# A change to a kernel

A Trainium2 kernel in raw Bass. Each change is traced through the code before it is run; then its result is given, and at the end why.

## The inputs

The reference program's inputs, by name, type and shape:

~~~text
x: float32 [2, 384, 128, 128]
L0_conv_w_qkv: float32 [1152, 384]
L0_conv_w_dw: float32 [1152, 1, 3, 3]
L0_conv_w_proj: float32 [384, 384]
L0_conv_temperature: float32 [8, 1, 1]
L0_conv_a1: float32 [1]
L0_conv_a2: float32 [1]
L0_conv_a3: float32 [1]
L0_conv_a4: float32 [1]
L1_conv_fft_filter: float32 [384, 8, 5]
L1_conv_w_in: float32 [384, 384]
L1_conv_w_dw: float32 [384, 1, 3, 3]
L1_conv_w_out: float32 [384, 192]
~~~

## The kernel

This version passes the check below. Parts that the changes do not touch are left out, as marked.

~~~python
from contextlib import ExitStack
import numpy as np
import concourse.bass as bass
from concourse import mybir
F32 = mybir.dt.float32
F32R = mybir.dt.float32r
ALU = mybir.AluOpType
ACT = mybir.ActivationFunctionType
AX_X = mybir.AxisListType.X
P = 128
B = 2
CH = 384
T = CH // P
W = 128
HEADS = 8
HC = CH // HEADS
PAIRS = HEADS // 2
SLOT = 64
R = 8
CW = R * W
HALF = CW // 2
UR, UW = R + 2, W + 2
QT = 3 * CH // P
KT = 2 * CH // P
GROUP = 12
BLK = P // R
NBLK = W // BLK
GN_EPS = 1e-5
TOPK = [HC // 2, HC * 2 // 3, HC * 3 // 4, HC * 4 // 5]
LOWEST = -3.0e38
FIRST_TAP = 4
DVE_TAPS = [0, 1, 2, 3, 5, 6, 7, 8]
def after(engine, semaphore, value):
    if not isinstance(value, int) or value > 0:
        engine.wait_ge(semaphore, value)
def end_waits(engine, passed):
    engine.sem_inc(passed, 1)
def over_chunks(engine, chunks, body, alone=1):
# ... lines 39 to 70 left out
def norm_coefficients(nc, ctx, name, partials, group_avg, psum, out):
    def sem(what):
        return ctx.enter_context(nc.semaphore(f"{name}_{what}"))
    step, avg_in, avg_out, dev_in, dev_out, root = (
        sem(w) for w in ("step", "avg_in", "avg_out", "dev_in", "dev_out", "root"))
    own = ctx.enter_context(nc.sbuf_tensor(f"{name}_own", [P, B, 2], F32))
    dev = ctx.enter_context(nc.sbuf_tensor(f"{name}_dev", [P, B], F32))
    var = ctx.enter_context(nc.sbuf_tensor(f"{name}_var", [P, B], F32))
    std = ctx.enter_context(nc.sbuf_tensor(f"{name}_std", [P, B], F32))
    tmp = ctx.enter_context(nc.sbuf_tensor(f"{name}_tmp", [P, B], F32))
    def vector(dve):
# ... lines 82 to 105 left out
        then_wait(nc.vector.tensor_scalar(out[:, :, 2], var[:], -1.0, None, ALU.mult))
    def tensor(pe):
        pe.wait_ge(avg_in, 1)
        nc.tensor.matmul(psum[:, 0:2 * B], group_avg[:], own[:].rearrange("p b s -> p (b s)"),
                         start=True, stop=True).then_inc(avg_out, 1)
        pe.wait_ge(dev_in, 1)
        nc.tensor.matmul(psum[:, 8:8 + B], group_avg[:], dev[:], start=True, stop=True).then_inc(dev_out, 1)
    def scalar(act):
        act.wait_ge(root, 1)
        nc.scalar.activation(dev[:], var[:], ACT.Sqrt).then_inc(root, 1)
    return vector, tensor, scalar
def two_layers(nc, x, wqkv, wdw0, wproj, temperature, a1, a2, a3, a4, filt, win, wdw1, wout,
               identity_in, group_in, forward_in, inverse_in, spread_in, out):
    H = x.shape[2]
    C = H // R
    xv, ov = (a.rearrange("b (p t) h w -> b p t (h w)", t=T) for a in (x, out))
    v_d = nc.dram_tensor("v_scratch", [B, T, P, (H + R) * W], F32).ap()
    x1_d = nc.dram_tensor("x1_scratch", [B, P, T, H * W], F32).ap()
    gram_d = nc.dram_tensor("gram_scratch", [B, PAIRS, 2 * HC, 2 * HC], F32).ap()
    norm_d = nc.dram_tensor("norm_scratch", [B, KT * P], F32).ap()
    mix_d = nc.dram_tensor("mix_scratch", [B, CH, CH], F32).ap()
    with ExitStack() as whole:
        def keep(name, shape):
            return whole.enter_context(nc.sbuf_tensor(name, shape, F32))
        banks = whole.enter_context(nc.psum_tensor("banks", [P, 8, 512], F32))
# ... lines 131 to 135 left out
        with ExitStack() as ctx:
            def sb(name, shape):
                return ctx.enter_context(nc.sbuf_tensor(name, shape, F32))
            def sem(name):
                return ctx.enter_context(nc.semaphore(name))
            PIECES = C // 2
# ... lines 142 to 145 left out
            block = ctx.enter_context(nc.Block())
            vector, tensor, scalar = norm_coefficients(nc, ctx, "gn0", partials, group_avg,
                                                       banks[:, 0, :], gn0)
            @block.sync
            def _(sp):
                sp.dma_start(group_avg[:], group_in).then_inc(consts_loaded, 16)
                sp.dma_start(identity[:], identity_in).then_inc(consts_loaded, 16)
                for b in range(B):
                    def load(c, s):
                        after(sp, st_used, b * PIECES + c - 1)
                        end_waits(sp, passed)
                        sp.dma_start(xs[:, s], xv[b][:, :, bass.ds(c * (2 * CW), 2 * CW)]).then_inc(st_loaded[s], 16)
                    over_chunks(sp, PIECES, load)
                sp.wait_ge(consts_loaded, 32)
            @block.vector
            def _(dve):
                for b in range(B):
                    def stats(c, s):
                        dve.wait_ge(st_loaded[s], (c - s + b * PIECES) * 8 + 16)
                        for t in range(T):
                            for h in range(4):
                                last = nc.vector.bn_stats(
                                    partials[:, b, bass.ds(c * (T * 24) + (t * 4 + h) * 6, 6)],
                                    xs[:, s, t, h * HALF:(h + 1) * HALF])
                        last.then_inc(st_used, 1)
                    over_chunks(dve, PIECES, stats)
                dve.wait_ge(st_used, B * PIECES)
                vector(dve)
            @block.tensor
            def _(pe):
                pe.wait_ge(consts_loaded, 32)
                tensor(pe)
            @block.scalar
            def _(act):
                scalar(act)
        with ExitStack() as ctx:
            def sb(name, shape, dtype=F32):
                return ctx.enter_context(nc.sbuf_tensor(name, shape, dtype))
            def sem(name):
                return ctx.enter_context(nc.semaphore(name))
            ORDER = [6, 0, 3, 7, 1, 4, 8, 2, 5]
            LEAD, POOLED, TURNED = 6, [7, 8], [0, 3, 1, 4, 2, 5]
            STEPS = 2 * QT
            NC = C + 1
            CHAIN = len(DVE_TAPS)
            EARLY = 2
            LATE = CHAIN - EARLY - 1
            POOL_TAPS = len(DVE_TAPS)
            PRODUCTS = 4
            PIECES = [(0, R // 2), (R // 2, R)]
            LEAD_AT = [2, 3, 4, 6, 7, 8, 9, 10]
            TURN_AT = {11: (0, 0, 0), 12: (0, 1, 0), 14: (1, 0, 0), 15: (1, 1, 0), 17: (2, 0, 0), 0: (2, 1, 1),
                       2: (3, 0, 1), 3: (3, 1, 1), 5: (4, 0, 1), 6: (4, 1, 1), 8: (5, 0, 1), 9: (5, 1, 1)}
            GRAM_AT = {17: (0, 0), 5: (1, 1), 11: (2, 1), 12: (3, 1)}
            GRAM_ADDED_AT = 3
            CENTRE_AT = {4: (0, 0), 7: (1, 0), 10: (2, 0), 13: (3, 0), 16: (4, 0), 1: (5, 1)}
            POOL_CENTRE_AT = {9: (0, 0), 0: (1, 1)}
            PRODUCT_AT = {10 + i: (0, i, 0) for i in range(8)} | {1 + i: (1, i, 1) for i in range(8)}
            HIGH_AT = [9, 10, 11]
            EDGE_ORDER = [6, 0, 3, 1, 4, 2, 5, 7, 8]
# ... lines 206 to 250 left out
            def first_chunk(c):
                return isinstance(c, int) and c == 0
# ... lines 253 to 267 left out
            def _(sp):
                sp.dma_start(wq_raw, wqkv.rearrange("(p t) o -> p t o", t=T)).then_inc(weights_loaded, 16)
                sp.dma_start(taps[:], wdw0.rearrange("(t p) k -> p t k", p=P)).then_inc(weights_loaded, 16)
                def load(b, c):
                    after(sp, xn_ready, (b * C + c) * T)
                    end_waits(sp, passed)
                    sp.dma_start(xs[:], xv[b][:, :, bass.ds(c * CW, CW)]).then_inc(x_loaded, 16)
                load(0, 0)
                for b in range(B):
                    def carry(c, t):
                        end_waits(sp, passed)
                        sp.dma_start(u[:, t, 0:2, 1:1 + W], u[:, t, R:UR, 1:1 + W]).then_inc(carried[t], 16)
                    def store(c, i, source):
                        n = 1 if tail(c) else R
                        end_waits(sp, passed)
                        sp.dma_start(v_d[b, i][:, bass.ds(c * CW, n * W)], source[:, 0:n * W]).then_inc(v_stored[i], 16)
                    def carry_turned(c, d):
                        sp.wait_ge(y_ready, (b * NC + c) * KT + d + 1)
                        carry(c, TURNED[d])
                    def finish_pooled(c, e):
                        sp.wait_ge(pooled, ((b * NC + c) * 2 + e + 1) * POOL_TAPS)
                        if not tail(c):
                            carry(c, POOLED[e])
                        store(c, 1 + e, pool_y[:, e])
                    def finish_lead(c):
                        sp.wait_ge(lead_ready, (b * NC + c + 1) * R)
                        if not tail(c):
                            carry(c, LEAD)
                        sp.wait_ge(lead_kept, (b * NC + c + 1) * R)
                        store(c, 0, lead_y)
                    def chunk(c, s):
                        new = following(b, c)
                        if new:
                            load(*new)
                        if not first_chunk(c):
                            for d in (3, 4, 5):
                                carry_turned(c - 1, d)
                            finish_pooled(c - 1, 1)
                        carry_turned(c, 0)
                        carry_turned(c, 1)
                        finish_lead(c)
                        carry_turned(c, 2)
                        finish_pooled(c, 0)
                    over_chunks(sp, C, chunk)
                    for d in (3, 4, 5):
                        carry_turned(C - 1, d)
                    finish_pooled(C - 1, 1)
                    finish_lead(C)
                    for e in range(2):
                        finish_pooled(C, e)
                for i in range(T):
                    sp.wait_ge(v_stored[i], B * NC * 16)
            @block.tensor
            def _(pe):
                pe.wait_ge(split, 3)
                for b in range(B):
                    def project(c, s, j):
                        m = (b * C + c) * STEPS + j
                        t, h = ORDER[j // 2], j % 2
                        after(pe, u_written, m - 1)
                        for k in range(T):
                            for i, (w, xp) in enumerate(((w_high, x_high), (w_low, x_high), (w_high, x_low))):
                                last = nc.tensor.matmul(up[h], w[:, k, t * P:(t + 1) * P],
                                                        xp[:, s, k, h * HALF:(h + 1) * HALF],
                                                        start=(k == 0 and i == 0), stop=(k == T - 1 and i == 2))
                        last.then_inc(up_ready, 1)
                    def convolve_lead(c, r):
# ... lines 335 to 342 left out
                        for tap in range(9):
                            last = nc.tensor.matmul(lead_ps, lead_diag[:, tap, :],
                                                    u[:, LEAD, r + tap // 3, tap % 3:tap % 3 + W],
                                                    start=(tap == 0), stop=(tap == 8))
                        last.then_inc(lead_ready, R if tail(c) else 1)
                    def turn(c, d, i):
# ... lines 349 to 352 left out
                        for r in range(r0, r1):
                            at = r - PIECES[i][0]
                            last = nc.tensor.transpose(turned[:, at * P:(at + 1) * P], y[:, d % 2, r * W:(r + 1) * W],
                                                       identity[:])
                        last.then_inc(turned_ready, len(PIECES) if tail(c) else 1)
                    def multiply_gram(c, p, lead_rows):
# ... lines 359 to 366 left out
                        for r in range(r0, r1):
                            last = nc.tensor.matmul(gram_ps[:, left], qkT[:, r, left], qkT[:, r, right],
                                                    start=(r == r0), stop=(r == r1 - 1))
                        last.then_inc(gram_ready, 1)
# ... lines 371 to 401 left out
            def _(act):
# ... lines 403 to 410 left out
                for b in range(B):
# ... lines 412 to 421 left out
                    def wait_window(c, t):
                        if tail(c):
                            act.wait_ge(edges, b * 2 * QT + 1 + EDGE_ORDER.index(t))
                        else:
                            act.wait_ge(u_written, (b * C + c) * STEPS + 2 * ORDER.index(t) + 2)
                    def tap_product(to, c, t, tap):
                        r0, r1 = rows_of_chunk(c)
                        if t in POOLED and not tail(c):
                            r0 = 0
                        return nc.scalar.activation(image(to, r0, r1), shifted(t, tap, r0, r1), ACT.Copy,
                                                    scale=taps[:, t, tap:tap + 1])
                    def centre(c, d):
# ... lines 434 to 510 left out
                    for d in range(KT):
# ... lines 512 to 517 left out
                        if d + 2 < KT:
                            centre(C, d + 2)
            @block.gpsimd
            def _(pool):
                nc.gpsimd.memset(u[:], 0.0).then_inc(cleared, 1)
                nc.gpsimd.memset(gram[:], 0.0).then_inc(cleared, 1)
                def split_low(b, c, s):
                    for k in range(T):
                        pool.wait_ge(high_ready, (b * C + c) * T + k + 1)
                        nc.gpsimd.tensor_tensor(x_low[:, s, k], xs[:, k], x_high[:, s, k].bitcast(F32),
                                                ALU.subtract).then_inc(xn_ready, 1)
                split_low(0, 0, 0)
                for b in range(B):
                    def convolve(c, e):
                        m = (b * NC + c) * 2 + e
                        r1 = 1 if tail(c) else R
                        to = pool_y[:, e, 0:r1 * W]
                        pool.wait_ge(pool_centred, m + 1)
                        for i in range(POOL_TAPS):
                            pool.wait_ge(products, m * POOL_TAPS + i + 1)
                            after(pool, pooled, m * POOL_TAPS + i)
                            nc.gpsimd.tensor_tensor(to, to, product[:, i % PRODUCTS, 0:r1 * W], ALU.add).then_inc(pooled, 1)
                    def clear_below(t):
                        pool.wait_ge(carried[t], (b + 1) * C * 16)
                        nc.gpsimd.memset(u[:, t, 2, 1:1 + W], 0.0).then_inc(edges, 1)
                    def chunk(c, s):
                        if not first_chunk(c):
                            convolve(c - 1, 1)
                        if following(b, c):
                            split_low(*following(b, c), 1 - s)
                        convolve(c, 0)
                    over_chunks(pool, C, chunk)
                    for t in EDGE_ORDER[:4]:
                        clear_below(t)
                    convolve(C - 1, 1)
                    for t in EDGE_ORDER[4:]:
                        clear_below(t)
                    for e in range(2):
                        convolve(C, e)
                    if b + 1 < B:
                        for t in EDGE_ORDER:
                            if t == LEAD:
                                pool.wait_ge(lead_ready, (b + 1) * NC * R)
                            elif t in POOLED:
                                pool.wait_ge(pooled, (b + 1) * NC * 2 * POOL_TAPS)
                            else:
                                pool.wait_ge(y_ready, (b * NC + C) * KT + TURNED.index(t) + 1)
                            nc.gpsimd.memset(u[:, t, 0:2, 1:1 + W], 0.0).then_inc(edges, 1)
            @block.vector
            def _(dve):
# ... lines 568 to 574 left out
                def normalise(b, c):
                    dve.wait_ge(x_loaded, (b * C + c + 1) * 16)
                    nc.vector.tensor_scalar(xs[:], xs[:], gn0[:, b, 0:1], gn0[:, b, 1:2],
                                            ALU.subtract, ALU.mult).then_inc(normalised, 1)
# ... lines 579 to 584 left out
                def add_tap(b, c, d, k):
# ... lines 586 to 592 left out
                    else:
                        dve.wait_ge(late_taps, n * LATE + k - EARLY)
                    to, done = acc[d % 2], early_taps if k < EARLY else late_taps
                    if k == CHAIN - 1:
                        after(dve, squared, n - 1)
                        after(dve, turned_ready, (n - 1) * len(PIECES))
                        to, done = y[:, d % 2], y_ready
                    nc.vector.scalar_tensor_tensor(image(to, r0, r1), shifted(t, tap, r0, r1), taps[:, t, tap:tap + 1],
                                                   image(acc[d % 2], r0, r1), ALU.mult, ALU.add).then_inc(done, 1)
                dve.wait_ge(cleared, 2)
# ... lines 603 to 621 left out
        with ExitStack() as ctx:
            def sb(name, shape):
                return ctx.enter_context(nc.sbuf_tensor(name, shape, F32))
            def sem(name):
                return ctx.enter_context(nc.semaphore(name))
            NB = B * PAIRS
# ... lines 628 to 654 left out
            def _(sp):
                with nc.allow_non_contiguous_dma(reason="tables of a few hundred numbers"):
                    wpv = wproj.rearrange("(p s i) o -> s i p o", s=2, i=HC)
                    tv = temperature.rearrange("(p s) a b -> s (a b) p", s=2)
                    sp.wait_ge(t_zeroed, 1)
                    for s in range(2):
                        sp.dma_start(wp[s * SLOT:s * SLOT + HC], wpv[s]).then_inc(t_loaded, 16)
                        sp.dma_start(temp[s * SLOT:(s + 1) * SLOT], tv[s].to_broadcast([SLOT, PAIRS])).then_inc(t_loaded, 16)
                    for i, a in enumerate((a1, a2, a3, a4)):
                        sp.dma_start(gains[:, i:i + 1], a.rearrange("(a b) -> a b", a=1).to_broadcast([P, 1])).then_inc(t_loaded, 16)
                    for b in range(B):
                        sp.dma_start(gram_d[b].rearrange("r i j -> i r j"),
                                     gram[0:2 * HC, b, :].rearrange("p (r j) -> p r j", r=PAIRS)).then_inc(t_moved, 16)
                    sp.wait_ge(t_norm, 1)
                    for b in range(B):
                        sp.dma_start(norm_d[b].rearrange("(t p) -> p t", p=P), rn[:, b * KT:(b + 1) * KT]).then_inc(t_back, 16)
                    sp.wait_ge(t_back, 16 * B)
                    sp.wait_ge(t_moved, 16 * B)
                    for n in range(NB):
                        for s in range(2):
                            own = slice(s * HC, (s + 1) * HC)
                            sp.dma_start(qk[s * SLOT:s * SLOT + HC, n, :], gram_d[n // PAIRS, n % PAIRS][own, own]
                                         ).then_inc(t_moved, 16)
                    for b in range(B):
                        nq = norm_d[b, 0:CH].rearrange("(p s i) -> s i p", s=2, i=HC)
                        nk = norm_d[b, CH:2 * CH].rearrange("(a p s i) -> s a p i", a=1, s=2, i=HC)
                        for s in range(2):
                            sp.dma_start(qn[s * SLOT:s * SLOT + HC, b, :], nq[s]).then_inc(t_back, 16)
                            sp.dma_start(kn[s * SLOT:(s + 1) * SLOT, b], nk[s].to_broadcast([SLOT, PAIRS, HC])).then_inc(t_back, 16)
                for n in range(NB):
                    b, p = n // PAIRS, n % PAIRS
                    sp.wait_ge(t_mt_kept, n + 1)
                    for s in range(2):
                        row = (2 * p + s) * HC
                        sp.dma_start(mix_d[b, row:row + HC, :], mt[s * SLOT:s * SLOT + HC, n, :]).then_inc(t_stored, 16)
                sp.wait_ge(t_stored, 16 * 2 * NB)
            @block.scalar
            def _(act):
                act.wait_ge(t_root, 1)
                nc.scalar.activation(nt0[:], ssq[:], ACT.Sqrt).then_inc(t_root, 1)
                act.wait_ge(t_exp, 1)
                for n in range(NB):
                    last = nc.scalar.activation(expd[:, n, :], logits[:, n, :], ACT.Exp, bias=lowered[:, n:n + 1])
                last.then_inc(t_exp, 1)
                for n in range(NB):
                    act.wait_ge(t_mt, n + 1)
                    nc.scalar.copy(mt[:, n, :], banks[:, n, 0:CH]).then_inc(t_mt_kept, 1)
            @block.tensor
            def _(pe):
                pe.wait_ge(t_diag, 1)
                pe.wait_ge(t_loaded, 16 * 8)
                for n in range(NB):
                    nc.tensor.matmul(banks[:, n, 0:CH], diag[:, n, :], wp[:, n % PAIRS, :],
                                     start=True, stop=True).then_inc(t_mt, 1)
            @block.vector
# ... lines 710 to 761 left out
        with ExitStack() as ctx:
            def sb(name, shape, dtype=F32):
                return ctx.enter_context(nc.sbuf_tensor(name, shape, dtype))
            def sem(name):
                return ctx.enter_context(nc.semaphore(name))
# ... lines 767 to 781 left out
            block = ctx.enter_context(nc.Block())
            vector, tensor, scalar = norm_coefficients(nc, ctx, "gn1", partials, group_avg,
                                                       banks[:, 7, :], gn1)
            @block.sync
            def _(sp):
                for b in range(B):
                    sp.dma_start(mix[:, b], mix_d[b].rearrange("(k p) o -> p k o", p=P)).then_inc(mix_loaded, 16)
                def load_v(b, c, s):
                    after(sp, v_split, (b * C + c - 1) * T)
                    end_waits(sp, passed)
                    sp.dma_start(vs[:, s], v_d[b].rearrange("t p n -> p t n")[:, :, bass.ds(c * CW + W, CW)]
                                 ).then_inc(v_loaded[s], 16)
                load_v(0, 0, 0)
                for b in range(B):
                    def load(c, s):
                        i = b * C + c
                        if not (isinstance(c, int) and c == C - 1):
                            load_v(b, c + 1, 1 - s)
                        elif b + 1 < B:
                            load_v(b + 1, 0, 0)
                        after(sp, counted, (i - 1) * T)
                        end_waits(sp, passed)
                        after(sp, x1_stored[s], (b * C + c - s) * 8)
                        end_waits(sp, passed)
                        sp.dma_start(xs[:, s], xv[b][:, :, bass.ds(c * CW, CW)]).then_inc(x_loaded[s], 16)
                    over_chunks(sp, C, load)
            @block.tensor
            def _(pe):
                pe.wait_ge(mix_split, 2)
                for b in range(B):
                    def chunk(c, s):
                        pe.wait_ge(v_split, (b * C + c + 1) * T)
                        for m in range(T):
                            i = (b * C + c) * T + m
                            after(pe, x1_ready, i - 1)
                            for h in range(2):
                                for k in range(T):
                                    for j, (w, v) in enumerate(((mix_high, v_high), (mix_low, v_high), (mix_high, v_low))):
                                        last = nc.tensor.matmul(
                                            up[(s * T + m) % 2][:, h * HALF:(h + 1) * HALF],
                                            w[:, b, k, m * P:(m + 1) * P], v[:, s, k, h * HALF:(h + 1) * HALF],
                                            start=(k == 0 and j == 0), stop=(k == T - 1 and j == 2))
                            last.then_inc(mixed_ready, 1)
                    over_chunks(pe, C, chunk)
                tensor(pe)
            @block.scalar
            def _(act):
                for b in range(B):
                    def store(c, s):
                        act.wait_ge(x1_ready, (b * C + c + 1) * T)
                        end_waits(act, passed)
                        act.dma_start(x1_d[b][:, :, bass.ds(c * CW, CW)], xs[:, s]).then_inc(x1_stored[s], 16)
                    over_chunks(act, C, store)
                for s in range(2):
                    act.wait_ge(x1_stored[s], B * C * 8)
                scalar(act)
            @block.gpsimd
            def _(pool):
                for b in range(B):
                    def split_low(c, s):
                        i = b * C + c
                        pool.wait_ge(high_ready, i + 1)
                        after(pool, mixed_ready, (i - 1) * T)
                        for k in range(T):
                            nc.gpsimd.tensor_tensor(v_low[:, s, k], vs[:, s, k], v_high[:, s, k].bitcast(F32),
                                                    ALU.subtract).then_inc(v_split, 1)
                    over_chunks(pool, C, split_low)
            @block.vector
            def _(dve):
                dve.wait_ge(mix_loaded, 16 * B)
                nc.vector.tensor_copy(mix_high[:], mix[:]).then_inc(mix_split, 1)
                dve.wait_ge(mix_split, 1)
                nc.vector.tensor_tensor(mix_low[:], mix[:], mix_high[:].bitcast(F32), ALU.subtract).then_inc(mix_split, 1)
                def split_high(b, c, s):
                    i = b * C + c
                    dve.wait_ge(v_loaded[s], (i - s) * 8 + 16)
                    after(dve, mixed_ready, (i - 1) * T)
                    nc.vector.tensor_copy(v_high[:, s], vs[:, s]).then_inc(high_ready, 1)
                split_high(0, 0, 0)
                for b in range(B):
                    def chunk(c, s):
                        if not (isinstance(c, int) and c == C - 1):
                            split_high(b, c + 1, 1 - s)
                        elif b + 1 < B:
                            split_high(b + 1, 0, 0)
                        dve.wait_ge(x_loaded[s], (b * C + c - s) * 8 + 16)
                        for m in range(T):
                            i = (b * C + c) * T + m
                            dve.wait_ge(mixed_ready, i + 1)
                            nc.vector.tensor_tensor(xs[:, s, m, :], up[(s * T + m) % 2], xs[:, s, m, :],
                                                    ALU.add).then_inc(x1_ready, 1)
                            dve.wait_ge(x1_ready, i + 1)
                            for h in range(2):
                                last = nc.vector.bn_stats(
                                    partials[:, b, bass.ds(c * (T * 12) + (m * 2 + h) * 6, 6)],
                                    xs[:, s, m, h * HALF:(h + 1) * HALF])
                            last.then_inc(counted, 1)
                    over_chunks(dve, C, chunk)
                dve.wait_ge(counted, B * C * T)
                vector(dve)
        with ExitStack() as ctx:
            def sb(name, shape, dtype=F32):
                return ctx.enter_context(nc.sbuf_tensor(name, shape, dtype))
            def sem(name):
                return ctx.enter_context(nc.semaphore(name))
            NC = C + 1
            H2 = CH // 2
            REST = H2 - P
            CHAIN = len(DVE_TAPS)
            PRODUCTS = 4
            OUTS = 2 * T
            POOLED, CONVOLVED = 0, [2, 1]
            COEF_LAG, INV_LAG = 2, 4
            CENTRE_AT = {4: (0, 1), 7: (1, 1)}
            POOL_CENTRE_AT = 4
            PRODUCT_AT = {4: (0, 1, 1), 5: (1, 3, 1), 6: (3, 4, 1), 7: (4, 5, 1), 0: (5, 6, 2), 1: (6, 7, 2), 2: (7, 8, 2)}
            NORMALISE_AT, HIGH_AT = {0: 0, 2: 1, 3: 2}, {1: 0, 3: 1, 6: 2}
            GELU_REST_AT, ASIDE_AT, GELU_AT, GATE_AT = 0, 1, 3, 4
            TAPS_AT = {5: (0, 0, 3, 1), 6: (0, 3, 6, 1), 7: (0, 6, 8, 1), 0: (1, 0, 2, 2), 1: (1, 2, 4, 2), 2: (1, 4, 6, 2),
                       3: (1, 6, 8, 2)}
            OUT_AT = {5: (0, 2), 6: (1, 2), 7: (2, 2), 0: (3, 3), 1: (4, 3), 2: (5, 3)}
            SUM_AT = {6: (0, 2), 7: (1, 2), 0: (2, 3), 1: (3, 3), 2: (4, 3), 3: (5, 3)}
            wi_high, wi_low = sb("wi_high", [P, T, CH], F32R), sb("wi_low", [P, T, CH], F32R)
            wo = sb("wo", [P, 2, CH])
            taps = sb("taps1", [P, T, 9])
            forward, inverse = sb("forward", [P, P]), sb("inverse", [P, P])
            half_filter = sb("half_filter", [R * (R // 2 + 1), CH])
            spread = sb("spread", [R * (R // 2 + 1), P])
            filt_sb = sb("filt_sb", [P, CH])
            xw = sb("f_xw", [P, T, CW])
            x_high, x_low = sb("f_high", [P, 2, T, CW], F32R), sb("f_low", [P, 2, T, CW], F32R)
            xr = sb("f_xr", [P, 2, T, CW])
            pixels = sb("pixels", [P, 2, CH])
            spectra = sb("spectra", [P, 2, CH])
            u = sb("f_u", [P, 2, T, UR, UW])
            wi_raw = sb("wi_raw", [P, T, CH])
            y = sb("f_y", [P, 2, 2, CW])
            product = sb("f_product", [P, PRODUCTS, CW])
            aside = sb("aside", [REST, CW])
            s1_ps = [banks[:, i, 0:CH] for i in (0, 1)]
            coef_ps, inv_ps = banks[:, 2, 0:CH], banks[:, 3, 0:CH]
            acc = banks[:, 4:6, :].rearrange("p a n -> p (a n)")
            out_ps = [banks[:, i, :] for i in (6, 7)]
            f_weights, filter_ready, f_cleared = sem("f_weights"), sem("f_filter"), sem("f_cleared")
            passed = sem("f_passed")
            wi_split = sem("f_wi_split")
            x_loaded = sem("f_x")
            r_loaded = [sem("f_r0"), sem("f_r1")]
            o_stored = [sem("f_o0"), sem("f_o1")]
            normalised = sem("f_normalised")
            high_ready = sem("f_high_ready")
            xn_ready = sem("f_xn_ready")
            s1_ready = sem("f_s1")
            pixels_kept = sem("f_pixels")
            coef_ready = sem("f_coef")
            filtered = sem("f_filtered")
            inv_ready = sem("f_inv")
            u_written = sem("f_u_written")
            window_ready = sem("f_window")
            centred = sem("f_centred")
            tapped = sem("f_tapped")
            pool_centred = sem("f_pool_centred")
            products = sem("f_products")
            pooled = sem("f_pooled")
            gelu_done = sem("f_gelu")
            rest_done = sem("f_rest")
            freed = sem("f_freed")
            gated = sem("f_gated")
            out_ready = sem("f_out")
            summed = sem("f_summed")
            block = ctx.enter_context(nc.Block())
            def over_slots(engine, body):
                for b in range(B):
                    for k in range(4):
                        body(b, k, k % 2)
                    with engine.Fori(2, (C - 2) // 2) as pair:
                        for odd in (0, 1):
                            body(b, 2 * pair + odd, odd)
                    for k in range(C - 2, NC):
                        body(b, k, k % 2)
                for k in range(4):
                    body(B, k, k % 2)
            def chunk_at(b, k, back):
                if not isinstance(k, int):
                    return b, k - back
                b, c = (b, k - back) if k >= back else (b - 1, k - back + NC)
                return (b, c) if 0 <= b < B else None
            def transformed(b, k, j=0):
                if not isinstance(k, int):
                    return True
                return b < B and (k < C if j >= 0 else 1 <= k <= C)
            def following(b, c):
                if not isinstance(c, int) or c < C - 1:
                    return b, c + 1
                return (b + 1, 0) if b + 1 < B else None
            def tail(c):
                return isinstance(c, int) and c == C
            def first_chunk(c):
                return isinstance(c, int) and c == 0
            def height(c):
                return 1 if tail(c) else R
            def place(b, odd, back):
                return (b + odd + back) % 2
            def shifted(t, s, tap, rows):
                dy, dx = tap // 3, tap % 3
                return u[:, s, t, dy:dy + rows, dx:dx + W]
            def rows_of(ap, rows):
                return ap[:, 0:rows * W].rearrange("p (r w) -> p r w", w=W)
            def blocked(ap):
                return ap.rearrange("p (r j w) -> p r j w", r=R, w=BLK)
            def in_blocks(ap):
                return ap.rearrange("p (j r w) -> p r j w", r=R, w=BLK)
            @block.sync
            def _(sp):
                loads = [(wi_raw[:], win.rearrange("(p t) o -> p t o", t=T)), (wo[:, 0, :], wout[0:P]),
                         (wo[0:REST, 1, :], wout[P:H2]), (taps[:], wdw1.rearrange("(t p) k -> p t k", p=P)),
                         (forward[:], forward_in), (inverse[:], inverse_in),
                         (half_filter[:], filt), (spread[:], spread_in)]
                for to, source in loads:
                    sp.dma_start(to, source).then_inc(f_weights, 16)
                sp.wait_ge(f_cleared, 2)
                def load(b, c):
                    after(sp, xn_ready, (b * C + c) * T)
                    end_waits(sp, passed)
                    sp.dma_start(xw[:], x1_d[b][:, :, bass.ds(c * CW, CW)]).then_inc(x_loaded, 16)
                load(0, 0)
                load(0, 1)
                def slot(b, k, odd):
                    done = chunk_at(b, k, 3)
                    if done:
                        pb, c = done
                        g, s = pb * NC + c, place(b, odd, 3)
                        sp.wait_ge(summed, (g + 1) * OUTS)
                        end_waits(sp, passed)
                        if first_chunk(c):
                            sp.dma_start(ov[pb][:, :, 0:CW - W], xr[:, s, :, W:]).then_inc(o_stored[s], 16)
                        else:
                            sp.dma_start(ov[pb][:, :, bass.ds(c * CW - W, height(c) * W)],
                                         xr[:, s, :, 0:height(c) * W]).then_inc(o_stored[s], 16)
                    before = chunk_at(b, k, 1)
                    if before:
                        pb, c = before
                        g, s = pb * NC + c, place(b, odd, 1)
                        after(sp, o_stored[s], (g - s) * 8)
                        end_waits(sp, passed)
                        if first_chunk(c):
                            sp.dma_start(xr[:, s, :, W:], x1_d[pb][:, :, 0:CW - W]).then_inc(r_loaded[s], 16)
                        else:
                            sp.dma_start(xr[:, s, :, 0:height(c) * W],
                                         x1_d[pb][:, :, bass.ds(c * CW - W, height(c) * W)]).then_inc(r_loaded[s], 16)
                    if transformed(b, k):
                        new = following(b, k)
                        new = new and following(*new)
                        if new:
                            load(*new)
                over_slots(sp, slot)
                for s in range(2):
                    sp.wait_ge(o_stored[s], (B * NC - s + 1) // 2 * 16)
            @block.tensor
            def _(pe):
                pe.wait_ge(f_weights, 16 * 8)
                nc.tensor.matmul(banks[:, 7, 0:CH], spread[:], half_filter[:], start=True, stop=True).then_inc(filter_ready, 1)
                pe.wait_ge(filter_ready, 2)
                pe.wait_ge(wi_split, 2)
                def project(b, k, odd, j):
                    q = (b * C + k) * NBLK + j
                    if j == 0:
                        pe.wait_ge(xn_ready, (b * C + k + 1) * T)
                    after(pe, pixels_kept, q - 1)
                    for t in range(T):
                        for i, (xp, w) in enumerate(((x_high, wi_high), (x_low, wi_high), (x_high, wi_low))):
                            last = nc.tensor.matmul(s1_ps[j % 2], xp[:, odd, t, j * P:(j + 1) * P], w[:, t, :],
                                                    start=(t == 0 and i == 0), stop=(t == T - 1 and i == 2))
                    last.then_inc(s1_ready, 1)
                def transform(b, k, j):
                    p = (b * C + k) * NBLK + j
                    pe.wait_ge(pixels_kept, p + 1)
                    after(pe, filtered, p)
                    nc.tensor.matmul(coef_ps, forward[:], pixels[:, j % 2, :], start=True, stop=True).then_inc(coef_ready, 1)
                def transform_back(b, k, j):
                    p = (b * C + k) * NBLK + j
                    pe.wait_ge(filtered, p + 1)
                    after(pe, u_written, p)
                    for t in range(T):
                        last = nc.tensor.matmul(inv_ps[:, t * P:(t + 1) * P], spectra[:, j % 2, t * P:(t + 1) * P],
                                                inverse[:], start=True, stop=True)
                    last.then_inc(inv_ready, 1)
                def project_out(b, c, s, w):
                    g = b * NC + c
                    m, h = w // 2, w % 2
                    n = W if tail(c) else HALF
                    from_ = 0 if tail(c) else h * HALF
                    if w == 0:
                        pe.wait_ge(gated, g + 1)
                    after(pe, summed, g * OUTS + w - 1)
                    to = out_ps[w % 2][:, 0:n]
                    nc.tensor.matmul(to, wo[:, 0, m * P:(m + 1) * P], y[:, s, 0, from_:from_ + n], start=True, stop=False)
                    nc.tensor.matmul(to, wo[0:REST, 1, m * P:(m + 1) * P], y[0:REST, s, 1, from_:from_ + n],
                                     start=False, stop=True).then_inc(out_ready, 1)
                def slot(b, k, odd):
                    for j in range(NBLK):
                        if transformed(b, k):
                            project(b, k, odd, j)
                        if transformed(b, k, j - COEF_LAG):
                            transform(b, k, j - COEF_LAG)
                        if transformed(b, k, j - INV_LAG):
                            transform_back(b, k, j - INV_LAG)
                        if j in OUT_AT:
                            w, back = OUT_AT[j]
                            if chunk_at(b, k, back):
                                project_out(*chunk_at(b, k, back), place(b, odd, back), w)
                over_slots(pe, slot)
            @block.scalar
            def _(act):
                act.wait_ge(filter_ready, 1)
                nc.scalar.copy(filt_sb[:], banks[:, 7, 0:CH]).then_inc(filter_ready, 1)
                act.wait_ge(f_weights, 16 * 8)
                act.wait_ge(f_cleared, 2)
                def normalise(b, c, t):
                    if t == 0:
                        act.wait_ge(x_loaded, (b * C + c + 1) * 16)
                    nc.scalar.activation(xw[:, t, :], xw[:, t, :], ACT.Identity, bias=gn1[:, b, 2:3],
                                         scale=gn1[:, b, 1:2]).then_inc(normalised, 1)
                def split_high(b, c, s, t):
                    act.wait_ge(normalised, (b * C + c) * T + t + 1)
                    if t == 0:
                        after(act, s1_ready, (b * C + c - 1) * NBLK)
                    nc.scalar.copy(in_blocks(x_high[:, s, t, :]), blocked(xw[:, t, :])).then_inc(high_ready, 1)
                for t in range(T):
                    normalise(0, 0, t)
                    split_high(0, 0, 0, t)
                def keep_pixels(b, k, j):
                    q = (b * C + k) * NBLK + j
                    act.wait_ge(s1_ready, q + 1)
                    after(act, coef_ready, q - 1)
                    nc.scalar.copy(pixels[:, j % 2, :], s1_ps[j % 2]).then_inc(pixels_kept, 1)
                def write_window(b, k, s, j):
                    p = (b * C + k) * NBLK + j
                    g = b * NC + k
                    if j == 0:
                        after(act, tapped, (g - 1) * 2 * CHAIN)
                        after(act, window_ready, g)
                    act.wait_ge(inv_ready, p + 1)
                    at = 1 + j % NBLK * BLK
                    nc.scalar.copy(u[:, s, :, 2:UR, at:at + BLK], inv_ps.rearrange("p (t r w) -> p t r w", t=T, r=R)
                                   ).then_inc(u_written, 1)
                def wait_window(b, c):
                    act.wait_ge(u_written, (b * C + (C if tail(c) else c + 1)) * NBLK)
                    act.wait_ge(window_ready, b * NC + c + 1)
                def tap_product(to, c, s, t, tap):
                    rows = height(c)
                    return nc.scalar.activation(rows_of(to, rows), shifted(t, s, tap, rows), ACT.Copy,
                                                scale=taps[:, t, tap:tap + 1])
                def centre(b, c, s, i):
                    g = b * NC + c
                    if i == 0:
                        wait_window(b, c)
                        after(act, out_ready, (g - 1) * OUTS)
                        after(act, freed, g)
                    else:
                        act.wait_ge(tapped, (2 * g + 1) * CHAIN)
                    tap_product(acc, c, s, CONVOLVED[i], FIRST_TAP).then_inc(centred, 1)
                def pool_centre(b, c, s):
                    tap_product(y[:, s, 0], c, s, POOLED, FIRST_TAP).then_inc(pool_centred, 1)
                def pool_product(b, c, s, i):
                    after(act, pooled, (b * NC + c) * CHAIN + i - PRODUCTS + 1)
                    tap_product(product[:, i % PRODUCTS], c, s, POOLED, DVE_TAPS[i]).then_inc(products, 1)
                def slot(b, k, odd):
                    for j in range(NBLK):
                        if transformed(b, k):
                            keep_pixels(b, k, j)
                        if j in CENTRE_AT:
                            i, back = CENTRE_AT[j]
                            if chunk_at(b, k, back):
                                centre(*chunk_at(b, k, back), place(b, odd, back), i)
                        if j == POOL_CENTRE_AT and chunk_at(b, k, 1):
                            pool_centre(*chunk_at(b, k, 1), place(b, odd, 1))
                        if transformed(b, k, j - INV_LAG):
                            write_window(b, k, place(b, odd, 0 if j >= INV_LAG else 1), j - INV_LAG)
                        if j in PRODUCT_AT:
                            i0, i1, back = PRODUCT_AT[j]
                            if chunk_at(b, k, back):
                                for i in range(i0, i1):
                                    pool_product(*chunk_at(b, k, back), place(b, odd, back), i)
                        two = chunk_at(b, k, 2)
                        if two:
                            g, s, n = two[0] * NC + two[1], place(b, odd, 2), height(two[1]) * W
                            if j == GELU_REST_AT:
                                act.wait_ge(tapped, (2 * g + 1) * CHAIN)
                                nc.scalar.activation(y[0:REST, s, 1, 0:n], y[0:REST, s, 1, 0:n], ACT.Gelu
                                                     ).then_inc(rest_done, 1)
                            if j == ASIDE_AT:
                                after(act, gated, g)
                                nc.scalar.copy(aside[:, 0:n], y[REST:2 * REST, s, 1, 0:n]).then_inc(rest_done, 1)
                            if j == GELU_AT:
                                act.wait_ge(pooled, (g + 1) * CHAIN)
                                nc.scalar.activation(y[:, s, 0, 0:n], y[:, s, 0, 0:n], ACT.Gelu).then_inc(gelu_done, 1)
                        new = following(b, k) if transformed(b, k) else None
                        if new and j in NORMALISE_AT:
                            normalise(*new, NORMALISE_AT[j])
                        if new and j in HIGH_AT:
                            split_high(*new, 1 - odd, HIGH_AT[j])
                over_slots(act, slot)
            @block.gpsimd
            def _(pool):
                nc.gpsimd.memset(u[:], 0.0).then_inc(f_cleared, 1)
                nc.gpsimd.memset(xr[:], 0.0).then_inc(f_cleared, 1)
                pool.wait_ge(f_cleared, 2)
                def split_low(b, c, s, t):
                    pool.wait_ge(high_ready, (b * C + c) * T + t + 1)
                    nc.gpsimd.tensor_tensor(in_blocks(x_low[:, s, t, :]), blocked(xw[:, t, :]),
                                            in_blocks(x_high[:, s, t, :]).bitcast(F32),
                                            ALU.subtract).then_inc(xn_ready, 1)
                def add(b, c, s, i):
                    n = (b * NC + c) * CHAIN + i
                    if i == 0:
                        pool.wait_ge(pool_centred, b * NC + c + 1)
                    pool.wait_ge(products, n + 1)
                    after(pool, pooled, n)
                    to = y[:, s, 0, 0:height(c) * W]
                    nc.gpsimd.tensor_tensor(to, to, product[:, i % PRODUCTS, 0:height(c) * W], ALU.add).then_inc(pooled, 1)
                def carry(b, c, s):
                    g = b * NC + c
                    after(pool, tapped, (g - 1) * 2 * CHAIN)
                    after(pool, products, (g - 1) * CHAIN)
                    if first_chunk(c):
                        nc.gpsimd.memset(u[:, s, :, 0:2, :], 0.0).then_inc(window_ready, 1)
                        return
                    pool.wait_ge(u_written, (b * C + c) * NBLK)
                    if tail(c):
                        nc.gpsimd.memset(u[:, s, :, 2, :], 0.0)
                    end_waits(pool, passed)
                    nc.gpsimd.tensor_copy(u[:, s, :, 0:2, :], u[:, 1 - s, :, R:UR, :]).then_inc(window_ready, 1)
                for t in range(T):
                    split_low(0, 0, 0, t)
                def slot(b, k, odd):
                    one, two = chunk_at(b, k, 1), chunk_at(b, k, 2)
                    new = following(b, k) if transformed(b, k) else None
                    for i in (5, 6, 7):
                        if two:
                            add(*two, place(b, odd, 2), i)
                        if new and i > 5:
                            split_low(*new, 1 - odd, i - 6)
                    if chunk_at(b, k, 0):
                        carry(b, k, place(b, odd, 0))
                    for i in range(5):
                        if one:
                            add(*one, place(b, odd, 1), i)
                        if new and i == 2:
                            split_low(*new, 1 - odd, 2)
                over_slots(pool, slot)
            @block.vector
            def _(dve):
                dve.wait_ge(f_weights, 16 * 8)
                dve.wait_ge(filter_ready, 2)
                nc.vector.tensor_copy(wi_high[:], wi_raw[:]).then_inc(wi_split, 1)
                dve.wait_ge(wi_split, 1)
                nc.vector.tensor_tensor(wi_low[:], wi_raw[:], wi_high[:].bitcast(F32), ALU.subtract).then_inc(wi_split, 1)
                def filter_block(b, k, j):
                    p = (b * C + k) * NBLK + j
                    dve.wait_ge(coef_ready, p + 1)
                    after(dve, inv_ready, p - 1)
                    nc.vector.tensor_tensor(spectra[:, j % 2, :], coef_ps, filt_sb[:], ALU.mult).then_inc(filtered, 1)
                def add_tap(b, c, s, i, n):
                    g = b * NC + c
                    rows, t, tap = height(c), CONVOLVED[i], DVE_TAPS[n]
                    if n == 0:
                        dve.wait_ge(centred, 2 * g + i + 1)
                    else:
                        dve.wait_ge(tapped, (2 * g + i) * CHAIN + n)
                    to = y[:, s, 1] if i == 0 and n == CHAIN - 1 else acc
                    nc.vector.scalar_tensor_tensor(rows_of(to, rows), shifted(t, s, tap, rows), taps[:, t, tap:tap + 1],
                                                   rows_of(acc, rows), ALU.mult, ALU.add).then_inc(tapped, 1)
                def gate(b, c, s):
                    g = b * NC + c
                    n = height(c) * W
                    dve.wait_ge(tapped, (2 * g + 2) * CHAIN)
                    dve.wait_ge(gelu_done, g + 1)
                    nc.vector.tensor_tensor(y[:, s, 0, 0:n], acc[:, 0:n], y[:, s, 0, 0:n], ALU.mult).then_inc(freed, 1)
                    dve.wait_ge(rest_done, 2 * g + 2)
                    dve.wait_ge(freed, g + 1)
                    nc.vector.tensor_tensor(y[0:REST, s, 1, 0:n], y[0:REST, s, 1, 0:n], aside[:, 0:n],
                                            ALU.mult).then_inc(gated, 1)
                def add_residual(b, c, s, w):
                    g = b * NC + c
                    if w == 0:
                        dve.wait_ge(r_loaded[s], (g - s) * 8 + 16)
                    dve.wait_ge(out_ready, g * OUTS + w + 1)
                    if tail(c) and w % 2:
                        dve.wait_ge(summed, g * OUTS + w)
                        dve.sem_inc(summed, 1)
                        return
                    n = W if tail(c) else HALF
                    to = xr[:, s, w // 2, w % 2 * HALF:w % 2 * HALF + n]
                    nc.vector.tensor_tensor(to, out_ps[w % 2][:, 0:n], to, ALU.add).then_inc(summed, 1)
                def slot(b, k, odd):
                    for j in range(NBLK):
                        i, n0, n1, back = TAPS_AT.get(j, (0, 0, 0, 0))
                        conv = chunk_at(b, k, back) if n1 else None
                        if conv and n0:
                            add_tap(*conv, place(b, odd, back), i, n0)
                        if j in SUM_AT:
                            w, past = SUM_AT[j]
                            if chunk_at(b, k, past):
                                add_residual(*chunk_at(b, k, past), place(b, odd, past), w)
                        if j == GATE_AT and chunk_at(b, k, 2):
                            gate(*chunk_at(b, k, 2), place(b, odd, 2))
                        if conv and n0 and n0 + 1 < n1:
                            add_tap(*conv, place(b, odd, back), i, n0 + 1)
                        if transformed(b, k, j - COEF_LAG):
                            filter_block(b, k, j - COEF_LAG)
                        for n in range(n0 + 2 if n0 else n0, n1):
                            if conv:
                                add_tap(*conv, place(b, odd, back), i, n)
                over_slots(dve, slot)
def kernel(x, L0_conv_w_qkv, L0_conv_w_dw, L0_conv_w_proj, L0_conv_temperature, L0_conv_a1, L0_conv_a2,
# ... lines 1298 to 1322 left out
    args = [nc.dram_tensor(name, a.shape, mybir.dt.from_np(a.dtype), kind="ExternalInput").ap()
            for name, a in arrays.items()]
    out = nc.dram_tensor("out", x.shape, F32, kind="ExternalOutput").ap()
# ... lines 1326 to 1329 left out
~~~

## The check

Each version is built for the chip and then run in the instruction-level simulator with its race detector on. The run must end, and the outputs must be finite and agree with the reference within bounds. A version can fail by a data race, a semaphore race, a deadlock, NaN or inf, wrong values, a read of memory that it has not written, or a refusal by the build. The simulator fills memory that was never written with NaN and refuses most reads of bytes that still belong to an earlier tile.

## Change 1, to the kernel above

~~~diff
--- before.py
+++ after.py
@@ -999,7 +999,7 @@
                          (half_filter[:], filt), (spread[:], spread_in)]
                 for to, source in loads:
                     sp.dma_start(to, source).then_inc(f_weights, 16)
-                sp.wait_ge(f_cleared, 2)
+                sp.wait_ge(f_cleared, 3)
                 def load(b, c):
                     after(sp, xn_ready, (b * C + c) * T)
                     end_waits(sp, passed)
@@ -1043,6 +1043,7 @@
                 nc.tensor.matmul(banks[:, 7, 0:CH], spread[:], half_filter[:], start=True, stop=True).then_inc(filter_ready, 1)
                 pe.wait_ge(filter_ready, 2)
                 pe.wait_ge(wi_split, 2)
+                pe.wait_ge(f_cleared, 3)
                 def project(b, k, odd, j):
                     q = (b * C + k) * NBLK + j
                     if j == 0:
@@ -1076,7 +1077,7 @@
                     after(pe, summed, g * OUTS + w - 1)
                     to = out_ps[w % 2][:, 0:n]
                     nc.tensor.matmul(to, wo[:, 0, m * P:(m + 1) * P], y[:, s, 0, from_:from_ + n], start=True, stop=False)
-                    nc.tensor.matmul(to, wo[0:REST, 1, m * P:(m + 1) * P], y[0:REST, s, 1, from_:from_ + n],
+                    nc.tensor.matmul(to, wo[:, 1, m * P:(m + 1) * P], y[:, s, 1, from_:from_ + n],
                                      start=False, stop=True).then_inc(out_ready, 1)
                 def slot(b, k, odd):
                     for j in range(NBLK):
@@ -1096,7 +1097,7 @@
                 act.wait_ge(filter_ready, 1)
                 nc.scalar.copy(filt_sb[:], banks[:, 7, 0:CH]).then_inc(filter_ready, 1)
                 act.wait_ge(f_weights, 16 * 8)
-                act.wait_ge(f_cleared, 2)
+                act.wait_ge(f_cleared, 3)
                 def normalise(b, c, t):
                     if t == 0:
                         act.wait_ge(x_loaded, (b * C + c + 1) * 16)
@@ -1187,6 +1188,8 @@
                 nc.gpsimd.memset(u[:], 0.0).then_inc(f_cleared, 1)
                 nc.gpsimd.memset(xr[:], 0.0).then_inc(f_cleared, 1)
                 pool.wait_ge(f_cleared, 2)
+                nc.gpsimd.memset(wo[REST:, 1, :], 0.0).then_inc(f_cleared, 1)
+                pool.wait_ge(f_cleared, 3)
                 def split_low(b, c, s, t):
                     pool.wait_ge(high_ready, (b * C + c) * T + t + 1)
                     nc.gpsimd.tensor_tensor(in_blocks(x_low[:, s, t, :]), blocked(xw[:, t, :]),
~~~

### Trace

1. The hunks in order.
   - SP: the wait before `load` goes from `f_cleared` 2 to 3.
   - PE: a new `pe.wait_ge(f_cleared, 3)` before `project`.
   - PE: the second matmul of `project_out` takes `wo[:, 1, ...]` and `y[:, s, 1, ...]`, 128 partitions in place of `0:REST`. It writes `out_ps` in banks 6 and 7.
   - ACT: its wait goes from 2 to 3.
   - Pool: a memset of `wo[REST:, 1, :]` with an increment of `f_cleared`, then a wait for 3.

2. The count of `f_cleared`. Pool increments it at `memset(u[:])`, `memset(xr[:])` and the new memset, 3 in all. Every increment comes from Pool, and the third is issued only after `pool.wait_ge(f_cleared, 2)`. Can a wait for 3 be met otherwise? No: the total is exactly 3, so all three must have completed. The remaining wait for 2 is Pool's own, met only by the first two, since the third stands behind it.

3. Can the new waits form a cycle? Pool waits on nothing foreign before its three memsets. SP issues its eight weight loads before its wait. PE's matmul on `spread` stands before the new wait, and ACT's copy to `filt_sb` before its own, so `filter_ready` reaches 2. DVE then raises `wi_split` to 2. All three memsets finish unconditionally, so no cycle exists.

4. The memset of `wo`. H2 = 192 and REST = 192 - 128 = 64. The tensor is `[P, 2, CH]`, so the slice covers partitions 64 to 127, 384 fp32 each. It is in SBUF, which the Trainium skill lets GpSimd write; PSUM is not touched. Does it collide with a load? SP writes `wo[:, 0, :]` (other columns) and `wo[0:REST, 1, :]` (partitions 0 to 63). No byte is shared. Earlier owners of that memory belong to the preceding block, and no instruction is added ahead of this block's start.

5. Who writes the stationary operand `wo[:, 1, m * P:(m + 1) * P]`? Partitions 0 to 63 come from the DMA, covered by `pe.wait_ge(f_weights, 16 * 8)`, whose eight increments of 16 are all required. Partitions 64 to 127 come from the memset, covered by the new PE wait. m runs 0 to 2, so columns end at 384, inside CH.

6. Who writes the upper half of `y[:, s, 1]`? An unwritten NaN times zero would still be NaN. `add_tap` at i = 0, n = 7 sets `to = y[:, s, 1]` with all 128 partitions over `rows * W` columns. For a full chunk this is 8 * 128 = 1024 columns; the matmul reads 0 to 511 or 512 to 1023. For the tail, rows = 1 and n = W = 128 with `from_` = 0, so it reads 0 to 127. Every column read has been written.

7. Is the parity the same? `place` gives (b + odd + back) % 2. With C = 16, NC = 17, chunk 0 of b = 0 is tapped in slot 1: (0 + 1 + 1) % 2 = 0. It is projected in slot 2: (0 + 0 + 2) % 2 = 0, then slot 3: (1 + 3) % 2 = 0. Across a batch, chunk 16 of b = 0 is tapped at b = 1, k = 0: (1 + 0 + 1) % 2 = 0; projected at k = 1, back 2: (1 + 1 + 2) % 2 = 0. They agree.

8. Read after write on the upper half. `gate` waits `tapped >= (2 * g + 2) * CHAIN`, which includes the write of step 6, and then increments `gated`. PE waits `gated >= g + 1` at w = 0. The upper half is thus complete before the matmul. ACT's `aside` copy also reads partitions 64 to 127, read against read.

9. Write after read: does the next writer overtake PE? Chunk g + 2 overwrites the same s in its slot at j = 7. Chunk g's w = 5 matmul is summed by DVE in that same slot at j = 3, after `dve.wait_ge(out_ready, g * OUTS + w + 1)`, that is 6g + 6. DVE issues the tap afterwards. In the tail this wait precedes the early return, so it still holds. In the `Fori` body the same slot order applies.

10. Values. The upper half holds the plain convolution, bounded fp32, neither gelu nor gate having touched it. The `wo` rows there are 0.0, so each product adds zero. The sum remains that of the 64 real rows. Does anything rewrite those `wo` rows later? No printed line does.

11. Operand legality. Both operands start at partition 0 with contraction 128, and both are fp32. Output is 128 partitions by at most 512 columns, one bank. The `start=True` then `start=False` pair keeps one group open, so the accumulation bits are used as before.

12. Weighing. The riskiest access is PE's read of `y[64:128, s, 1]`. It is closed by `add_tap`'s full-height write and `pe.wait_ge(gated, g + 1)`, with the overwrite held by the `out_ready` wait. The zeroed weights are closed by `pe.wait_ge(f_cleared, 3)`. `shifted` and `kernel` are partly unseen, but none of the changed bytes hinge on them. The forecast is a pass.

Verdict before the run: it passes the check (chance of passing: 95 in 100).

### Result

The version passed the check. It also gave the right result on a Trainium2 chip.

## Why change 1 passed

A near version failed with a data race:

~~~text
RaceCondition: Serialization hazard (Pool instruction with Q7 core 4 writing SBUF partitions 64-79 then Pool instruction with Q7 core 0 writing SBUF partitions 64-79): the earlier instruction is Pool instruction #772 and engine Pool is only synchronized with Pool instructions through #770 when the current instruction issues; two Q7 cores both reading, or both writing, the same 16 SBUF partitions at the same time can corrupt data and hang the Pool engine (seen on trn2 hardware). Make the Pool engine wait for the earlier instruction's completion before it issues the current one.
Earlier instruction:
[cut]
~~~

From that version to this one:

~~~diff
--- before.py
+++ after.py
@@ -1188,4 +1188,5 @@
                 nc.gpsimd.memset(u[:], 0.0).then_inc(f_cleared, 1)
                 nc.gpsimd.memset(xr[:], 0.0).then_inc(f_cleared, 1)
+                pool.wait_ge(f_cleared, 2)
                 nc.gpsimd.memset(wo[REST:, 1, :], 0.0).then_inc(f_cleared, 1)
                 pool.wait_ge(f_cleared, 3)
~~~

The change adds the Pool compute instruction `nc.gpsimd.memset(wo[REST:, 1, :], 0.0)`, whose output starts at partition 64. Its Q7 core 0 therefore covers partitions 64-79. In `nc.gpsimd.memset(xr[:], 0.0)`, which starts at 0, core 4 covers them. The two write different bytes, yet two cores would write the same 16 partitions.

The near version has no `pool.wait_ge(f_cleared, 2)` between them. The message reports core 4 writing partitions 64-79, then core 0, with Pool synchronized only through #770 while the earlier instruction is #772. That earlier one is likely the `xr` memset; the printed part does not name it. The restored wait makes both full-height memsets complete first. `pool.wait_ge(f_cleared, 3)` does the same before `split_low`, which starts at 0 again; a version without that wait was not run.

The rule is the message's. The Trainium skill's GPSIMD page supports it in part: consecutive Pool instructions are no barrier between cores.

The data side also holds. The 64 added `wo` rows are zero before PE reads them, through `pe.wait_ge(f_cleared, 3)`. The upper half of `y[:, s, 1]` is written by `add_tap` on all partitions, and `gate` waits for `tapped` before it raises `gated`.

The trace in hindsight. The forecast was right. One remark in step 12 is wrong: the `shifted` that the changed block uses, `def shifted(t, s, tap, rows)`, is printed in full, and only the earlier block's is left out. Nothing in the verdict rests on it. Steps 5, 6 and 8 close the widened matmul, and step 9 closes its overwrite: for w = 5 the wait is 6g + 6, at j = 3, before the tap at j = 7.

The sharpest risk was not named. Step 2 quotes `pool.wait_ge(f_cleared, 2)` as keeping the count in order, and step 4 compares bytes ("No byte is shared"). Neither asks which Q7 core serves partitions 64-79 when the start moves from 0 to 64 and back.

Step 7 takes "C = 16"; its parities recount correctly for that value. The pass settles in the simulator that the wider read meets no unwritten bytes, and the chip gave the right result too.

To carry over. When a Pool compute instruction with a non-zero start partition is added, map its Q7 cores from that start and check for a completion wait or an explicit drain between it and each earlier or later Pool instruction that reaches the same 16 partitions through another core, both reading or both writing, even where the bytes differ.
